# Latent attention layer with layer norm, rotary embedding and output projection

A Trainium2 kernel in raw Bass, and a series of changes to it. Each change is traced through the code, then its result is given.

`prepare` writes rearranged weights to DRAM scratch, and `layer` then walks four batches and eight head pairs in double steps of eight blocks, each block holding one long and one short query tile for two heads. Tensor fills the two `ring` slots with scores, Vector's `minimum` moves them into `probs` with a row minimum, and Scalar's `exponent` applies the exponential in place. Tensor then transposes the probabilities into `turn`, Scalar and Vector split them into high and low parts, and Tensor weighs the latent values into `u_ps` and projects them into `o_ps`, which `accumulate` adds to `acc`. Sync and Pool bring in weights and inputs and apply the rotary steps. Each engine has its own queue, and semaphores with running counts over all batches order the work between and within queues.

## The inputs

The reference program's inputs, by name, type and shape:

~~~text
L0_attn_x: float32 [4, 1024, 256]
L0_attn_W_kvd: float32 [256, 64]
L0_attn_b_kvd: float32 [64]
L0_attn_W_ku: float32 [64, 2048]
L0_attn_b_ku: float32 [2048]
L0_attn_W_vu: float32 [64, 2048]
L0_attn_b_vu: float32 [2048]
L0_attn_W_kr: float32 [64, 1024]
L0_attn_b_kr: float32 [1024]
L0_attn_W_qd: float32 [256, 192]
L0_attn_b_qd: float32 [192]
L0_attn_W_qu: float32 [192, 2048]
L0_attn_b_qu: float32 [2048]
L0_attn_W_qr: float32 [192, 1024]
L0_attn_b_qr: float32 [1024]
L0_attn_W_o: float32 [2048, 256]
L0_attn_b_o: float32 [256]
L0_ffn_weight: float32 [256, 256]
L0_ffn_bias: float32 [256]
~~~

## The kernel

This version passes the check below. Parts that the changes do not touch are left out, as marked.

~~~python
from contextlib import ExitStack
import numpy as np
import concourse.bass as bass
from concourse import mybir
F32 = mybir.dt.float32
F32R = mybir.dt.float32r
BF16 = mybir.dt.bfloat16
ACT = mybir.ActivationFunctionType
ALU = mybir.AluOpType
AX = mybir.AxisListType
ds = bass.ds
P = 128
NB, SEQ, HID = 4, 1024, 256
NH, HD, RD = 16, 128, 64
KVC, QC = 64, 192
NT = SEQ // P
HALF = SEQ // 2
PAIRS = NH // 2
SCALE = float(np.float32(1.0 / np.sqrt(HD + RD)))
EPS = 1e-5
MASKED = 1.0e30
LONG_SHORT = tuple((NT - 1 - n, n) for n in range(NT // 2))
BLOCKS = len(LONG_SHORT)
SCORE_ITEMS = 4
GROUPS = 5
assert all((long + 2) // 2 + (short + 2) // 2 == GROUPS for long, short in LONG_SHORT)
ROPE_K, QUERY_X, QUERY_Y = range(3)
PROJ_ITEMS = 3
ROPE_OPS, HI_OPS = 10, 4
LN_STEPS = 9
PROLOGUE = (("transpose", 0), ("transpose", 1), ("down", 0), ("down", 1), ("project", ROPE_K), ("project", QUERY_X),
            ("project", QUERY_Y), ("linear", 0), ("linear", 1), ("ku_bias", 0), ("natural", 0))
NEXT_PAIR = {(0, 1): [("project", ROPE_K)], (0, 3): [("project", QUERY_X)], (1, 1): [("project", QUERY_Y)]}
Y_BLOCK = 1
NEXT_READY = {(1, 3): [("transpose", 0)], (2, 1): [("transpose", 1)], (2, 3): [("down", 0)], (3, 1): [("down", 1)],
              (5, 3): [("linear", 0)], (6, 1): [("linear", 1)], (7, 3): [("ku_bias", 0), ("natural", 0)]}
MIDDLE, NEXT_BATCH, FINAL = range(3)
def inserted(kind, n, x):
    if kind == FINAL and n >= BLOCKS:
        return []
    return NEXT_PAIR.get((n % BLOCKS, x), []) + (NEXT_READY.get((n, x), []) if kind == NEXT_BATCH else [])
def ring_items(kind):
    items = []
    for n in range(2 * BLOCKS):
        for x in range(SCORE_ITEMS):
            items.append(("score", x, n))
            items += [(what, k, n) for what, k in inserted(kind, n, x)]
    return items
RING_ITEMS = {kind: ring_items(kind) for kind in (MIDDLE, NEXT_BATCH, FINAL)}
STEP_ITEMS = BLOCKS * SCORE_ITEMS + PROJ_ITEMS
BATCH_ITEMS = PAIRS * STEP_ITEMS + len(PROLOGUE) - PROJ_ITEMS
assert STEP_ITEMS * 2 == len(RING_ITEMS[MIDDLE]) and BATCH_ITEMS % 2 == 0
assert BATCH_ITEMS == (PAIRS // 2 - 1) * len(RING_ITEMS[MIDDLE]) + len(RING_ITEMS[NEXT_BATCH])
WQ = 2 * 2 * P
WK = P
WP_COLS = 2 * WQ + 2 * WK
WV_COLS = 2 * 2 * HID
def build(nc, x, W_kvd, b_kvd, W_ku, b_ku, W_vu, b_vu, W_kr, b_kr, W_qd, b_qd, W_qu, b_qu, W_qr, b_qr,
          W_o, b_o, W_ffn, b_ffn, cos_t, sin_t, out):
    wp_dram = nc.dram_tensor("wp_scratch", (PAIRS, P, WP_COLS), F32R).ap()
    wv_dram = nc.dram_tensor("wv_scratch", (PAIRS, P, WV_COLS), F32R).ap()
    with ExitStack() as ctx:
        def sb(name, shape, dt=F32):
            return ctx.enter_context(nc.sbuf_tensor(name, shape, dt))
        T = dict(
# ... lines 66 to 78 left out
def prepare(nc, T, W_kvd, b_kvd, W_ku, b_ku, W_vu, b_vu, W_kr, b_kr, W_qd, b_qd, W_qu, b_qu, W_qr, b_qr,
            W_o, b_o, W_ffn, b_ffn, cos_t, sin_t, wp_dram, wv_dram):
    with ExitStack() as ctx:
        ctx.enter_context(nc.allow_non_contiguous_dma(reason="biases as columns: a few thousand elements, once"))
        def sb(name, shape, dt=F32):
            return ctx.enter_context(nc.sbuf_tensor(name, shape, dt))
        def sem(name):
            return ctx.enter_context(nc.semaphore(name))
# ... lines 87 to 97 left out
        QA, QB, VU, KU = (slice(i * P, (i + 1) * P) for i in range(4))
        KU_BKU = slice(3 * P + 64, 4 * P + 1)
# ... lines 100 to 109 left out
        turn_ps = [ctx.enter_context(nc.psum_tensor(f"turn_ps{i}", [P, 2, 4 * P], F32)) for i in range(2)]
        fold_ps = ctx.enter_context(nc.psum_tensor("fold_ps", [P, 2, 512], F32))
        bias_ps = ctx.enter_context(nc.psum_tensor("bias_ps", [P, 512], F32))
        ffn_ps = ctx.enter_context(nc.psum_tensor("ffn_ps", [P, 512], F32))
# ... lines 114 to 124 left out
        CONST_DMAS = 2 + 2 + 3 + 2 + 1 + 4
        WHOLE_DMAS = 3 + 3 + 2 + 1
        TURN_DMAS = 4
        TURNS = PAIRS // 2
        AHEAD = 2
# ... lines 130 to 132 left out
            def load(turn):
                heads = ds(turn * (4 * HD), 4 * HD)
                for to, source in ((qu_a, W_qu[0:P, heads]), (qu_b, W_qu[P:QC, heads]), (ku, W_ku[:, heads]), (vu, W_vu[:, heads])):
                    sp.dma_start(to[:, :], source).then_inc(turn_loaded, 16)
            def store(p, i):
                sp.wait_ge(lo_ready, p * 3 + (3 + 3 * AHEAD))
                sp.dma_start(wp_dram[ds(p, 1)].rearrange("a p c -> p (a c)").bitcast(F32), wp_parts[i][:, :].bitcast(F32)).then_inc(parts_stored[i], 16)
                sp.dma_start(wv_dram[ds(p, 1)].rearrange("a p c -> p (a c)").bitcast(F32),
                             wv_parts[i][:, :, :, :].rearrange("p a b c -> p (a b c)").bitcast(F32)).then_inc(parts_stored[i], 16)
# ... lines 142 to 165 left out
            def load(to, source):
                pool.dma_start(to, source).then_inc(const_loaded, 16)
# ... lines 168 to 185 left out
            def turn(i, g):
                for h in range(2):
                    columns = slice((i * 2 + h) * HD, (i * 2 + h + 1) * HD)
                    to = turn_ps[i][:, h, :]
                    if h == 0 and i == 0:
                        pe.wait_ge(turn_loaded, g * (16 * TURN_DMAS) + 16 * TURN_DMAS)
                    pe.transpose(to[:, QA], qu_a[:, columns], ident[:, :])
                    for half in range(2):
                        for where, raw in ((QB, qu_b), (VU, vu), (KU, ku)):
                            mm = pe.transpose(to[:, where][:, half * 64:half * 64 + 64], raw[:, columns], ident[0:64, 0:64])
                    mm.then_inc(turned_ps_full, 1)
# ... lines 197 to 225 left out
            def load(to, source):
                act.dma_start(to, source).then_inc(whole_loaded, 16)
# ... lines 228 to 307 left out
def wq_flat(w):
    return w[:, :, :, :].rearrange("p a b c -> p (a b c)")
def layer(nc, T, x, wp_dram, wv_dram, out):
    with ExitStack() as ctx:
        def sb(name, shape, dt=F32):
            return ctx.enter_context(nc.sbuf_tensor(name, shape, dt))
        def sem(name):
            return ctx.enter_context(nc.semaphore(name))
# ... lines 316 to 344 left out
        ring = [ctx.enter_context(nc.psum_tensor(f"ring{i}", [P, SEQ], F32)) for i in range(2)]
        turn = [ctx.enter_context(nc.psum_tensor(f"turn{i}", [P, 512], F32)) for i in range(2)]
        u_ps = ctx.enter_context(nc.psum_tensor("u_ps", [P, 512], F32))
        o_ps = ctx.enter_context(nc.psum_tensor("o_ps", [P, 2, HID], F32))
# ... lines 349 to 365 left out
        SPREAD_DMAS = 4
        SWAP_DMAS = 4
        class At:
            def __init__(self, b, j, kind=MIDDLE, first=False):
                self.b = b
                self.kind, self.first = kind, first
                self.opening = first and isinstance(b, int) and b == 0
                self.item = b * BATCH_ITEMS + j * (2 * STEP_ITEMS) + len(PROLOGUE)
                self.pair = j * 2
                self.step = b * PAIRS + j * 2
                self.block = b * (PAIRS * BLOCKS) + j * (2 * BLOCKS)
                self.blocks = 2 * BLOCKS + (2 if kind == FINAL else 0)
            def now(self, n):
                return n < 2 * BLOCKS
            def before(self, n):
                return (n >= 1 or not self.opening) and n <= 2 * BLOCKS
            def past(self, n):
                return n >= 2 or not self.opening
            def next_pair(self, n):
                return 0 if self.kind == NEXT_BATCH and n >= BLOCKS else self.pair + n // BLOCKS + 1
            def has_next(self, n):
                return self.now(n) and not (self.kind == FINAL and n >= BLOCKS)
        def item_of(at, entry):
            return RING_ITEMS[at.kind].index(entry)
        def slot_of(i):
            return (len(PROLOGUE) + i) % 2
        def groups_of(n):
            return [(w, qt, kt, min(2, qt + 1 - kt)) for w, qt in enumerate(LONG_SHORT[n % BLOCKS])
                    for kt in range(0, qt + 1, 2)]
        def long_groups(n):
            return sum(w == 0 for w, *_ in groups_of(n))
        def probs_of(n, w, h):
            long, short = LONG_SHORT[n % BLOCKS]
            return probs[n % 2][h][:, (long + 1) * P * w:][:, 0:((long, short)[w] + 1) * P]
        @block.sync
        def _(sp):
            def swap(m, which):
                if which == 0:
                    sp.wait_ge(evacuated, m * PROJ_ITEMS + ROPE_K + 1)
                else:
                    sp.wait_ge(evacuated, m * PROJ_ITEMS + PROJ_ITEMS)
                    sp.wait_ge(rope_step, m * ROPE_OPS + 3)
                for rows, source in ((0, k_rope if which == 0 else q_y), (64, k_rope if which == 0 else q_x)):
                    for a, b in ((rows, rows + 32), (rows + 32, rows)):
                        sp.dma_start(swapped[a:a + 32, :], source[b:b + 32, :]).then_inc(swap_done, 16)
            def load_wp(pair, projected=None):
                if projected is not None:
                    sp.wait_ge(ring_full, projected)
                sp.dma_start(wp[:, :].bitcast(F32), wp_dram[ds(pair, 1)].rearrange("a p c -> p (a c)").bitcast(F32)).then_inc(wp_loaded, 16)
            def load_wv(pair, slot, blocks_done=None):
                if blocks_done is not None:
                    sp.wait_ge(acc_ready, blocks_done * 2)
                sp.dma_start(wv[slot][:, :, :, :].rearrange("p a b c -> p (a b c)").bitcast(F32),
                             wv_dram[ds(pair, 1)].rearrange("a p c -> p (a c)").bitcast(F32)).then_inc(wv_loaded, 16)
            def stack(b):
                sp.wait_ge(down_lo, b * 2 + 2)
                for rows, part in ((slice(0, 64), qb_kv_hi), (slice(64, P), qb_kv_lo)):
                    sp.dma_start(kv_stack[rows, :].bitcast(F32), part[64:P, :].bitcast(F32)).then_inc(stacked, 16)
                    sp.dma_start(qb_stack[rows, :].bitcast(F32), part[0:64, :].bitcast(F32)).then_inc(stacked, 16)
            def spread_keys(slot, blocks_done=None):
                if blocks_done is not None:
                    sp.wait_ge(min_ready, blocks_done * SCORE_ITEMS)
                for keys, part in ((k_hi[slot], qb_kv_hi), (k_lo[slot], qb_kv_lo)):
                    sp.dma_start(keys[0][0:64, :].bitcast(F32), part[64:P, :].bitcast(F32)).then_inc(keys_spread[slot], 16)
                    sp.dma_start(keys[1][64:P, :].bitcast(F32), part[64:P, :].bitcast(F32)).then_inc(keys_spread[slot], 16)
            def store(b):
                sp.wait_ge(acc_ready, (b + 1) * (PAIRS * BLOCKS * 2))
                sp.dma_start(out[ds(b, 1)].rearrange("a (t p) d -> p (a t) d", p=P), acc[:, :, :]).then_inc(stored, 16)
            def double_step(at):
                for slot in range(2):
                    n = slot * BLOCKS
                    if not at.has_next(n):
                        continue
                    m = at.step + slot + 1
                    if at.kind == NEXT_BATCH and slot == 1:
                        stack(at.b + 1)
                        spread_keys(0, at.block + BLOCKS)
                    if not at.opening and at.first and slot == 0:
                        spread_keys(1, at.block)
                    swap(m, 0)
                    swap(m, 1)
                    if not at.opening and at.first and slot == 0:
                        store(at.b - 1)
                    if not (at.kind == FINAL):
                        after = 0 if at.kind == NEXT_BATCH and slot == 0 else 1 if at.kind == NEXT_BATCH else at.pair + slot + 2
                        load_wp(after, at.item + item_of(at, ("project", QUERY_Y, n + Y_BLOCK)) + 1)
                    load_wv(at.next_pair(n), 1 - slot, None if at.opening and slot == 0 else at.block + n)
            load_wp(0)
            load_wv(0, 0)
# ... lines 455 to 459 left out
            load_wp(1, len(PROLOGUE))
            double_step(At(0, 0, first=True))
            with sp.Fori(0, NB - 1) as b:
                with sp.Fori(1, PAIRS // 2 - 1) as j:
                    double_step(At(b, j))
                double_step(At(b, PAIRS // 2 - 1, NEXT_BATCH))
                double_step(At(b + 1, 0, first=True))
            with sp.Fori(1, PAIRS // 2 - 1) as j:
                double_step(At(NB - 1, j))
            double_step(At(NB - 1, PAIRS // 2 - 1, FINAL))
            store(NB - 1)
            sp.wait_ge(stored, 16 * NB)
        @block.gpsimd
        def _(pool):
            def rope(m, slot):
                done = [m * ROPE_OPS]
                def step(to, a, b, op, *waits):
                    if not (isinstance(done[0], int) and done[0] == 0):
                        pool.wait_ge(rope_step, done[0])
                    for semaphore, value in waits:
                        pool.wait_ge(semaphore, value)
                    pool.tensor_tensor(to, a, b, op).then_inc(rope_step, 1)
                    done[0] = done[0] + 1
# ... lines 483 to 496 left out
            def load_x(b):
                pool.dma_start(x_sb[:, :, :], x[ds(b, 1)].rearrange("a (t p) d -> p (a t) d", p=P)).then_inc(x_loaded, 16)
            def residual(b):
                pool.wait_ge(xn_ready, b + 1)
                for t in range(NT):
                    pool.tensor_tensor(x_sb[:, t, :], x_sb[:, t, :], T["bias_out"][:, :], ALU.add).then_inc(residual_ready, 1)
            def double_step(at):
                for slot in range(2):
                    if at.kind == NEXT_BATCH and slot == 1:
                        residual(at.b + 1)
                    if at.has_next(slot * BLOCKS):
                        rope(at.step + slot + 1, 1 - slot)
            def load_next_x(b):
                pool.wait_ge(acc_ready, b * (PAIRS * BLOCKS * 2) + BLOCKS * 2)
                load_x(b + 1)
            load_x(0)
            residual(0)
            rope(0, 0)
            double_step(At(0, 0, first=True))
            with pool.Fori(0, NB - 1) as b:
                load_next_x(b)
                with pool.Fori(1, PAIRS // 2 - 1) as j:
                    double_step(At(b, j))
                double_step(At(b, PAIRS // 2 - 1, NEXT_BATCH))
                double_step(At(b + 1, 0, first=True))
            with pool.Fori(1, PAIRS // 2 - 1) as j:
                double_step(At(NB - 1, j))
            double_step(At(NB - 1, PAIRS // 2 - 1, FINAL))
        @block.scalar
        def _(act):
            def leave(what, k, item, slot, b, pair):
# ... lines 528 to 541 left out
            def leave_after(at, n, x):
                for what, k in inserted(at.kind, n, x):
                    item = item_of(at, (what, k, n))
                    leave(what, k, at.item + item, slot_of(item), at.b + 1, at.next_pair(n))
            def square_root(b):
                act.wait_ge(ln_step, b * LN_STEPS + 4)
                act.activation(root[:, :], var_eps[:, :], ACT.Sqrt).then_inc(root_ready, 1)
            def natural_high(b):
                act.wait_ge(nat_left, b + 1)
                act.activation(kv_nat[:, :, 0:KVC], nat_full, ACT.Identity).then_inc(nat_hi, 1)
            def high_keys(m, slot):
                act.wait_ge(rope_step, m * ROPE_OPS + 3)
                for h, rows in ((1, slice(0, 64)), (0, slice(64, P))):
                    act.activation(k_hi[slot][h][rows, :], k_rope[rows, :], ACT.Identity).then_inc(hi_step, 1)
            def high_queries(m, h, slot):
                act.wait_ge(rope_step, m * ROPE_OPS + 7 + h)
                act.activation(q_hi[slot][h][:, :], (q_x, q_y)[h][:, :], ACT.Identity).then_inc(hi_step, 1)
            def exponent(at, n, x):
                h, w = divmod(x, 2)
                act.wait_ge(min_ready, (at.block + n) * SCORE_ITEMS + x + 1)
                p = probs_of(n, w, h)
                r = (n * SCORE_ITEMS + x) % 8
                act.activation(p, p, ACT.Exp, scale=-1.0, bias=row_min[:, r:r + 1],
                               accum_out=row_sum[:, n % 4, w, h:h + 1]).then_inc(exp_ready, 1)
            def turned_high(at, n, g):
                width, r = groups_of(n)[g][3] * 2 * P, n * GROUPS + g
                act.wait_ge(turn_full, (at.block + n) * GROUPS + g + 1)
                act.activation(probs_hi[:, r % 4, 0:width], turn[r % 2][:, 0:width], ACT.Identity).then_inc(turned_hi, 1)
            def u_high(at, n, w):
                act.wait_ge(u_full, (at.block + n) * 2 + w + 1)
                act.activation(u_hi[w][:, :], u_ps[:, 0:2 * P], ACT.Identity).then_inc(u_hi_ready, 1)
            def double_step(at):
                for n in range(at.blocks):
                    now, before = at.now(n), at.before(n)
                    m, slot = at.step + n // BLOCKS + 1, 1 - n // BLOCKS
                    if before:
                        for g in range(3):
                            turned_high(at, n - 1, g)
                    if now:
                        exponent(at, n, 0)
                        exponent(at, n, 1)
                        leave_after(at, n, 1)
                    if before:
                        turned_high(at, n - 1, 3)
                        if long_groups(n - 1) == 3:
                            u_high(at, n - 1, 0)
                        turned_high(at, n - 1, 4)
                        if long_groups(n - 1) == 4:
                            u_high(at, n - 1, 0)
                    if now:
                        exponent(at, n, 2)
                        exponent(at, n, 3)
                        leave_after(at, n, 3)
                    if before:
                        u_high(at, n - 1, 1)
                    if at.first and n == 0:
                        natural_high(at.b)
                    if at.has_next(n):
                        if n % BLOCKS == 1:
                            high_keys(m, slot)
                        if n % BLOCKS == 2:
                            high_queries(m, 0, slot)
                            high_queries(m, 1, slot)
                    if at.kind == NEXT_BATCH and n == 0:
                        square_root(at.b + 1)
            square_root(0)
            for item, (what, k) in enumerate(PROLOGUE):
                leave(what, k, item, item % 2, 0, 0)
                if (what, k) == ("project", QUERY_Y):
                    high_keys(0, 0)
            high_queries(0, 0, 0)
            high_queries(0, 1, 0)
            double_step(At(0, 0, first=True))
            with act.Fori(0, NB - 1) as b:
                with act.Fori(1, PAIRS // 2 - 1) as j:
                    double_step(At(b, j))
                double_step(At(b, PAIRS // 2 - 1, NEXT_BATCH))
                double_step(At(b + 1, 0, first=True))
            with act.Fori(1, PAIRS // 2 - 1) as j:
                double_step(At(NB - 1, j))
            double_step(At(NB - 1, PAIRS // 2 - 1, FINAL))
        @block.vector
        def _(dve):
            def ln_moments(b):
                dve.wait_ge(x_loaded, b * 16 + 16)
                for t in range(NT):
                    last = dve.bn_stats(stats[:, t, :], x_sb[:, t, :])
                last.then_inc(ln_step, 1)
                dve.wait_ge(ln_step, b * LN_STEPS + 1)
                mean, diff, squares = (moments[:, i, :] for i in range(3))
                dve.tensor_tensor(mean, stats[:, :, 1], stats[:, :, 4], ALU.add)
                dve.tensor_tensor(diff, stats[:, :, 1], stats[:, :, 4], ALU.subtract)
                dve.tensor_tensor(squares, stats[:, :, 2], stats[:, :, 5], ALU.add).then_inc(ln_step, 1)
                dve.wait_ge(ln_step, b * LN_STEPS + 2)
                dve.tensor_scalar(mean, mean, 0.5, None, ALU.mult)
                dve.tensor_tensor(diff, diff, diff, ALU.mult)
                dve.tensor_scalar(squares, squares, 1.0 / HID, EPS, ALU.mult, ALU.add).then_inc(ln_step, 1)
                dve.wait_ge(ln_step, b * LN_STEPS + 3)
                dve.scalar_tensor_tensor(out=var_eps[:, :], in0=diff, scalar=0.25, in1=squares, op0=ALU.mult,
                                         op1=ALU.add).then_inc(ln_step, 1)
            def ln_normalize(b):
                dve.wait_ge(root_ready, b + 1)
                dve.reciprocal(rstd[:, :], root[:, :]).then_inc(ln_step, 1)
                dve.wait_ge(ln_step, b * LN_STEPS + 5)
                dve.tensor_tensor(newton[:, :], rstd[:, :], rstd[:, :], ALU.mult).then_inc(ln_step, 1)
                dve.wait_ge(ln_step, b * LN_STEPS + 6)
                dve.tensor_tensor(newton[:, :], newton[:, :], var_eps[:, :], ALU.mult).then_inc(ln_step, 1)
                dve.wait_ge(ln_step, b * LN_STEPS + 7)
                dve.tensor_scalar(newton[:, :], newton[:, :], -0.5, 1.5, ALU.mult, ALU.add).then_inc(ln_step, 1)
                dve.wait_ge(ln_step, b * LN_STEPS + 8)
                dve.tensor_tensor(rstd[:, :], rstd[:, :], newton[:, :], ALU.mult).then_inc(ln_step, 1)
                dve.wait_ge(ln_step, b * LN_STEPS + LN_STEPS)
                for t in range(NT):
                    last = dve.tensor_scalar(xn[:, t, :], x_sb[:, t, :], moments[:, 0, t:t + 1], rstd[:, t:t + 1],
                                             ALU.subtract, ALU.mult)
                last.then_inc(xn_ready, 1)
            def leave(what, k, item, slot, b):
                if what == "down":
                    dve.wait_ge(down_hi, b * 2 + k + 1)
                    dve.tensor_tensor((qa_lo, qb_kv_lo)[k][:, :], (down_a, down_b)[k], (qa_hi, qb_kv_hi)[k][:, :].bitcast(F32),
                                      ALU.subtract).then_inc(down_lo, 1)
                elif what == "ku_bias":
                    if not isinstance(b, int):
                        dve.wait_ge(min_ready, b * (PAIRS * BLOCKS * SCORE_ITEMS))
                    dve.wait_ge(ring_full, item + 1)
                    dve.tensor_tensor(c_t[:, :, :], ring[slot][:, 0:NT * NH].rearrange("p (t h) -> p t h", h=NH),
                                      T["c0"][:, :].unsqueeze(1).to_broadcast([P, NT, NH]), ALU.add).then_inc(c_ready, 1)
                elif what == "linear":
                    dve.wait_ge(residual_ready, b * NT + NT)
                    dve.wait_ge(ring_full, item + 1)
                    some = slice(k * NT // 2, (k + 1) * NT // 2)
                    dve.tensor_tensor(x_sb[:, some, :], ring[slot][:, :].rearrange("p (t n) -> p t n", n=HID), x_sb[:, some, :],
                                      ALU.add).then_inc(linear_ready, 1)
            def leave_after(at, n, x):
                for what, k in inserted(at.kind, n, x):
                    item = item_of(at, (what, k, n))
                    leave(what, k, at.item + item, slot_of(item), at.b + 1)
            def natural_low(b):
                dve.wait_ge(nat_hi, b + 1)
                dve.tensor_tensor(kv_nat[:, :, KVC:2 * KVC], nat_full, kv_nat[:, :, 0:KVC].bitcast(F32), ALU.subtract).then_inc(nat_ready, 1)
            def minimum(at, n, x):
                h, w = divmod(x, 2)
                qt = LONG_SHORT[n % BLOCKS][w]
                item, keys, r = item_of(at, ("score", x, n)), (qt + 1) * P, (n * SCORE_ITEMS + x) % 8
                if at.first and n == 0 and x == 0:
                    dve.wait_ge(c_ready, at.b + 1)
                dve.wait_ge(ring_full, at.item + item + 1)
                dve.tensor_scalar(probs_of(n, w, h), ring[slot_of(item)][:, 0:keys],
                                  c_t[:, qt, ds((at.pair + n // BLOCKS) * 2 + h, 1)], 3.0e38, ALU.subtract, ALU.min,
                                  accum_out=row_min[:, r:r + 1]).then_inc(min_ready, 1)
            def turned_low(at, n, g):
                width, r = groups_of(n)[g][3] * 2 * P, n * GROUPS + g
                dve.wait_ge(turned_hi, (at.block + n) * GROUPS + g + 1)
                dve.tensor_tensor(probs_lo[:, r % 4, 0:width], turn[r % 2][:, 0:width],
                                  probs_hi[:, r % 4, 0:width].bitcast(F32), ALU.subtract).then_inc(turned_ready, 1)
            def u_low(at, n, w):
                dve.wait_ge(u_hi_ready, (at.block + n) * 2 + w + 1)
                dve.tensor_tensor(u_lo[w][:, :], u_ps[:, 0:2 * P], u_hi[w][:, :].bitcast(F32), ALU.subtract).then_inc(u_ready, 1)
            def accumulate(at, n, w):
                qt, done = LONG_SHORT[n % BLOCKS][w], (at.block + n) * 2 + w + 1
                inv = row_inv[:, n % 4, w, :]
                dve.reciprocal(inv, row_sum[:, n % 4, w, :]).then_inc(inv_ready, 1)
                start = acc
                if at.first and 0 <= n < BLOCKS:
                    start = x_sb
                    if n == 0 and w == 0:
                        dve.wait_ge(linear_ready, at.b * 2 + 2)
                        if not at.opening:
                            dve.wait_ge(stored, at.b * 16)
                dve.wait_ge(inv_ready, done)
                dve.wait_ge(o_full, done)
                dve.scalar_tensor_tensor(out=acc[:, qt, :], in0=o_ps[:, 0, :], scalar=inv[:, 0:1],
                                         in1=start[:, qt, :], op0=ALU.mult, op1=ALU.add).then_inc(acc_half, 1)
                dve.wait_ge(acc_half, done)
                dve.scalar_tensor_tensor(out=acc[:, qt, :], in0=o_ps[:, 1, :], scalar=inv[:, 1:2],
                                         in1=acc[:, qt, :], op0=ALU.mult, op1=ALU.add).then_inc(acc_ready, 1)
            def low_keys(m, slot):
                for h, rows in ((1, slice(0, 64)), (0, slice(64, P))):
                    dve.wait_ge(hi_step, m * HI_OPS + 2 - h)
                    dve.tensor_tensor(k_lo[slot][h][rows, :], k_rope[rows, :], k_hi[slot][h][rows, :].bitcast(F32),
                                      ALU.subtract).then_inc(k_lo_ready, 1)
            def double_step(at):
                for n in range(at.blocks):
                    now, before, past = at.now(n), at.before(n), at.past(n)
                    if past:
                        accumulate(at, n - 2, 0)
                    if before:
                        turned_low(at, n - 1, 0)
                    if now:
                        minimum(at, n, 0)
                    if before:
                        turned_low(at, n - 1, 1)
                    if now:
                        minimum(at, n, 1)
                        leave_after(at, n, 1)
                    if at.kind == NEXT_BATCH and n == 0:
                        ln_moments(at.b + 1)
                    if at.kind == NEXT_BATCH and n == 1:
                        ln_normalize(at.b + 1)
                    if before:
                        turned_low(at, n - 1, 2)
                    if past:
                        accumulate(at, n - 2, 1)
                    if before:
                        turned_low(at, n - 1, 3)
                        if long_groups(n - 1) == 3:
                            u_low(at, n - 1, 0)
                    if now:
                        minimum(at, n, 2)
                    if before:
                        turned_low(at, n - 1, 4)
                        if long_groups(n - 1) == 4:
                            u_low(at, n - 1, 0)
                    if now:
                        minimum(at, n, 3)
                        leave_after(at, n, 3)
                    if before:
                        u_low(at, n - 1, 1)
                    if at.first and n == 0:
                        natural_low(at.b)
                    if at.has_next(n) and n % BLOCKS == 2:
                        low_keys(at.step + n // BLOCKS + 1, 1 - n // BLOCKS)
            ln_moments(0)
            ln_normalize(0)
            for item, (what, k) in enumerate(PROLOGUE):
                leave(what, k, item, item % 2, 0)
            low_keys(0, 0)
            double_step(At(0, 0, first=True))
            with dve.Fori(0, NB - 1) as b:
                with dve.Fori(1, PAIRS // 2 - 1) as j:
                    double_step(At(b, j))
                double_step(At(b, PAIRS // 2 - 1, NEXT_BATCH))
                double_step(At(b + 1, 0, first=True))
            with dve.Fori(1, PAIRS // 2 - 1) as j:
                double_step(At(NB - 1, j))
            double_step(At(NB - 1, PAIRS // 2 - 1, FINAL))
        @block.tensor
        def _(pe):
            def wait_read(what, k, b, step, blocks):
                if what == "score":
                    pe.wait_ge(min_ready, blocks * SCORE_ITEMS + k + 1)
                elif what == "project":
                    pe.wait_ge(evacuated, step * PROJ_ITEMS + k + 1)
                elif what == "transpose":
                    pe.wait_ge(xnt_ready, b * 2 + k + 1)
                elif what == "down":
                    pe.wait_ge(down_hi, b * 2 + k + 1)
                elif what == "linear":
                    pe.wait_ge(linear_ready, b * 2 + k + 1)
                elif what == "ku_bias":
                    pe.wait_ge(c_ready, b + 1)
                else:
                    pe.wait_ge(nat_left, b + 1)
            def slot_left(at, item):
                if item >= 2:
                    what, k, n = RING_ITEMS[at.kind][item - 2]
                    wait_read(what, k, at.b + 1, at.step + n // BLOCKS + 1, at.block + n)
                elif at.first:
                    what, k = PROLOGUE[item - 2]
                    wait_read(what, k, at.b, None, None)
                else:
                    wait_read("score", SCORE_ITEMS - 2 + item, None, None, at.block - 1)
            def fill(what, k, slot, b, step, first_pair):
                to = ring[slot]
# ... lines 806 to 851 left out
            def fill_after(at, n, x):
                for what, k in inserted(at.kind, n, x):
                    item = item_of(at, (what, k, n))
                    slot_left(at, item)
                    fill(what, k, slot_of(item), at.b + 1, at.step + n // BLOCKS + 1, at.kind == NEXT_BATCH and n >= BLOCKS)
            def scores(at, n, x, c):
                h, w = divmod(x, 2)
                qt, slot, item = LONG_SHORT[n % BLOCKS][w], n // BLOCKS, item_of(at, ("score", x, n))
                s = slot_of(item)
                if c == 0:
                    slot_left(at, item)
                queries = slice(qt * P, (qt + 1) * P)
                qh, ql = q_hi[slot][h][:, queries], q_lo[slot][h][:, queries]
                kh, kl = k_hi[slot][h], k_lo[slot][h]
                width = max(256, min(HALF, (qt + 1) * P - c * HALF))
                cols = slice(c * HALF, c * HALF + width)
                to = ring[s][:, cols]
                pe.matmul(to, qh, kh[:, cols], start=True, stop=False)
                last_half = qt * P // HALF == c
                if last_half:
                    pe.matmul(ring[s][:, queries], ident_bf[:, :], mask_bf[:, :], start=False, stop=False)
                pe.matmul(to, qh, kl[:, cols], start=False, stop=False)
                mm = pe.matmul(to, ql, kh[:, cols], start=False, stop=True)
                if last_half:
                    mm.then_inc(ring_full, 1)
            def turn_group(at, n, g):
                w, qt, first_kt, tiles = groups_of(n)[g]
                r = n * GROUPS + g
                if first_kt == 0:
                    pe.wait_ge(exp_ready, (at.block + n) * SCORE_ITEMS + 3 + w)
                for t in range(tiles):
                    for h in range(2):
                        kt = first_kt + t
                        mm = pe.transpose(turn[r % 2][:, (2 * t + h) * P:(2 * t + h + 1) * P],
                                          probs_of(n, w, h)[:, kt * P:(kt + 1) * P], ident[:, :])
                mm.then_inc(turn_full, 1)
            def weigh_group(at, n, g):
                w, qt, first_kt, tiles = groups_of(n)[g]
                r = n * GROUPS + g
                if at.first and n == 0 and g == 0:
                    pe.wait_ge(nat_ready, at.b + 1)
                if first_kt == 0 and w == 1:
                    pe.wait_ge(u_ready, (at.block + n) * 2 + 1)
                pe.wait_ge(turned_ready, (at.block + n) * GROUPS + g + 1)
                for t in range(tiles):
                    kt, cols = first_kt + t, slice(t * 2 * P, (t + 1) * 2 * P)
                    pe.matmul(u_ps[:, 0:2 * P], kv_nat[:, kt, :], probs_hi[:, r % 4, cols], start=(kt == 0), stop=False)
                    mm = pe.matmul(u_ps[:, 0:2 * P], kv_nat[:, kt, :], probs_lo[:, r % 4, cols], start=False, stop=(kt == qt))
                if kt == qt:
                    mm.then_inc(u_full, 1)
            def output(at, n, w):
                count = (at.block + n) * 2 + w
                slot = n // BLOCKS % 2
                if n % BLOCKS == 0 and w == 0:
                    pe.wait_ge(wv_loaded, (at.step + n // BLOCKS) * 16 + 16)
                pe.wait_ge(u_ready, count + 1)
                if not (at.opening and n == 0 and w == 0):
                    pe.wait_ge(acc_ready, count)
                for h in range(2):
                    hi, lo = u_hi[w][:, h * P:(h + 1) * P], u_lo[w][:, h * P:(h + 1) * P]
                    w_hi, w_lo = wv[slot][:, h, 0, :], wv[slot][:, h, 1, :]
                    pe.matmul(o_ps[:, h, :], hi, w_hi, start=True, stop=False)
                    pe.matmul(o_ps[:, h, :], lo, w_hi, start=False, stop=False)
                    mm = pe.matmul(o_ps[:, h, :], hi, w_lo, start=False, stop=True)
                mm.then_inc(o_full, 1)
            def head_ready(at, n, h):
                step, slot = at.step + n // BLOCKS, n // BLOCKS
                if at.first and h == 0:
                    pe.wait_ge(keys_spread[slot], at.b * (16 * SPREAD_DMAS) + 16 * SPREAD_DMAS)
                pe.wait_ge(rope_step, step * ROPE_OPS + ROPE_OPS - 1 + h)
                pe.wait_ge(hi_step, step * HI_OPS + HI_OPS - 1 + h)
                pe.wait_ge(k_lo_ready, step * 2 + 2)
            def double_step(at):
                for n in range(at.blocks):
                    now, before, past = at.now(n), at.before(n), at.past(n)
                    if now:
                        if n % BLOCKS == 0:
                            head_ready(at, n, 0)
                        scores(at, n, 0, 0)
                    if before:
                        turn_group(at, n - 1, 0)
                    if now:
                        scores(at, n, 0, 1)
                    if before:
                        turn_group(at, n - 1, 1)
                    if now:
                        scores(at, n, 1, 0)
                    if past:
                        output(at, n - 2, 1)
                    if before:
                        weigh_group(at, n - 1, 0)
                        turn_group(at, n - 1, 2)
                        weigh_group(at, n - 1, 1)
                    if now:
                        fill_after(at, n, 1)
                        if n % BLOCKS == 0:
                            head_ready(at, n, 1)
                        scores(at, n, 2, 0)
                    if before:
                        turn_group(at, n - 1, 3)
                        weigh_group(at, n - 1, 2)
                    if now:
                        scores(at, n, 2, 1)
                    if before:
                        turn_group(at, n - 1, 4)
                        weigh_group(at, n - 1, 3)
                    if now:
                        scores(at, n, 3, 0)
                        fill_after(at, n, 3)
                    if before:
                        weigh_group(at, n - 1, 4)
                        output(at, n - 1, 0)
            for item, (what, k) in enumerate(PROLOGUE):
                if item >= 2:
                    wait_read(*PROLOGUE[item - 2], 0, 0, None)
                fill(what, k, item % 2, 0, 0, True)
            double_step(At(0, 0, first=True))
            with pe.Fori(0, NB - 1) as b:
                with pe.Fori(1, PAIRS // 2 - 1) as j:
                    double_step(At(b, j))
                double_step(At(b, PAIRS // 2 - 1, NEXT_BATCH))
                double_step(At(b + 1, 0, first=True))
            with pe.Fori(1, PAIRS // 2 - 1) as j:
                double_step(At(NB - 1, j))
            double_step(At(NB - 1, PAIRS // 2 - 1, FINAL))
_INS = ["L0_attn_x", "L0_attn_W_kvd", "L0_attn_b_kvd", "L0_attn_W_ku", "L0_attn_b_ku", "L0_attn_W_vu", "L0_attn_b_vu",
        "L0_attn_W_kr", "L0_attn_b_kr", "L0_attn_W_qd", "L0_attn_b_qd", "L0_attn_W_qu", "L0_attn_b_qu", "L0_attn_W_qr",
        "L0_attn_b_qr", "L0_attn_W_o", "L0_attn_b_o", "L0_ffn_weight", "L0_ffn_bias"]
def rope_tables():
    steps = np.arange(0, RD, 2, dtype=np.float32) / np.float32(RD)
    inv_freq = np.float32(1.0) / np.power(np.float32(10000.0), steps, dtype=np.float32)
    angle = np.arange(SEQ, dtype=np.float32)[None, :] * inv_freq[:, None]
    cos, sin = np.cos(angle), np.sin(angle)
    return np.concatenate([cos] * 4, 0), np.concatenate([-sin, sin, -sin, sin], 0)
def kernel(**inputs):
# ... lines 987 to 992 left out
    for name, a in given:
        a = np.ascontiguousarray(a)
        arrays[f"in_{name}"] = a
        args.append(nc.dram_tensor(f"in_{name}", a.shape, mybir.dt.from_np(a.dtype), kind="ExternalInput").ap())
    out = nc.dram_tensor("out_0", (NB, SEQ, HID), F32, kind="ExternalOutput").ap()
# ... lines 998 to 1001 left out
~~~

## The check

Each version is built for the chip and then run in the instruction-level simulator with its race detector on. The run must end, and the outputs must be finite and agree with the reference within bounds. A version can fail by a data race (a PSUM bank conflict among them), a semaphore race, a deadlock, NaN or inf, wrong values, a read of memory that it has not written, or a refusal by the build. The simulator fills memory that was never written with NaN and refuses most reads of bytes that still belong to an earlier tile.

## Change 1, to the kernel above

~~~diff
--- before.py
+++ after.py
@@ -572,30 +572,36 @@
                 act.activation(u_hi[w][:, :], u_ps[:, 0:2 * P], ACT.Identity).then_inc(u_hi_ready, 1)
             def double_step(at):
                 for n in range(at.blocks):
-                    now, before = at.now(n), at.before(n)
+                    now, before, past = at.now(n), at.before(n), at.past(n)
                     m, slot = at.step + n // BLOCKS + 1, 1 - n // BLOCKS
                     if before:
-                        for g in range(3):
-                            turned_high(at, n - 1, g)
+                        turned_high(at, n - 1, 0)
+                    if past:
+                        u_high(at, n - 2, 1)
+                    if at.first and n == 1:
+                        natural_high(at.b)
+                    if before:
+                        turned_high(at, n - 1, 1)
                     if now:
                         exponent(at, n, 0)
+                    if before:
+                        turned_high(at, n - 1, 2)
+                    if now:
                         exponent(at, n, 1)
                         leave_after(at, n, 1)
                     if before:
                         turned_high(at, n - 1, 3)
                         if long_groups(n - 1) == 3:
                             u_high(at, n - 1, 0)
-                        turned_high(at, n - 1, 4)
-                        if long_groups(n - 1) == 4:
-                            u_high(at, n - 1, 0)
                     if now:
                         exponent(at, n, 2)
                         exponent(at, n, 3)
+                    if before:
+                        turned_high(at, n - 1, 4)
+                    if now:
                         leave_after(at, n, 3)
-                    if before:
-                        u_high(at, n - 1, 1)
-                    if at.first and n == 0:
-                        natural_high(at.b)
+                    if before and long_groups(n - 1) == 4:
+                        u_high(at, n - 1, 0)
                     if at.has_next(n):
                         if n % BLOCKS == 1:
                             high_keys(m, slot)
@@ -723,42 +729,43 @@
             def double_step(at):
                 for n in range(at.blocks):
                     now, before, past = at.now(n), at.before(n), at.past(n)
+                    if before:
+                        turned_low(at, n - 1, 0)
                     if past:
                         accumulate(at, n - 2, 0)
-                    if before:
-                        turned_low(at, n - 1, 0)
+                        u_low(at, n - 2, 1)
+                    if at.first and n == 1:
+                        natural_low(at.b)
                     if now:
                         minimum(at, n, 0)
                     if before:
                         turned_low(at, n - 1, 1)
                     if now:
                         minimum(at, n, 1)
+                    if before:
+                        turned_low(at, n - 1, 2)
+                    if past:
+                        accumulate(at, n - 2, 1)
+                    if now:
                         leave_after(at, n, 1)
                     if at.kind == NEXT_BATCH and n == 0:
                         ln_moments(at.b + 1)
                     if at.kind == NEXT_BATCH and n == 1:
                         ln_normalize(at.b + 1)
-                    if before:
-                        turned_low(at, n - 1, 2)
-                    if past:
-                        accumulate(at, n - 2, 1)
+                    if now:
+                        minimum(at, n, 2)
                     if before:
                         turned_low(at, n - 1, 3)
                         if long_groups(n - 1) == 3:
                             u_low(at, n - 1, 0)
                     if now:
-                        minimum(at, n, 2)
+                        minimum(at, n, 3)
                     if before:
                         turned_low(at, n - 1, 4)
                         if long_groups(n - 1) == 4:
                             u_low(at, n - 1, 0)
                     if now:
-                        minimum(at, n, 3)
                         leave_after(at, n, 3)
-                    if before:
-                        u_low(at, n - 1, 1)
-                    if at.first and n == 0:
-                        natural_low(at.b)
                     if at.has_next(n) and n % BLOCKS == 2:
                         low_keys(at.step + n // BLOCKS + 1, 1 - n // BLOCKS)
             ln_moments(0)
@@ -890,8 +897,8 @@
                 r = n * GROUPS + g
                 if at.first and n == 0 and g == 0:
                     pe.wait_ge(nat_ready, at.b + 1)
-                if first_kt == 0 and w == 1:
-                    pe.wait_ge(u_ready, (at.block + n) * 2 + 1)
+                if first_kt == 0 and not (at.opening and n == 0 and w == 0):
+                    pe.wait_ge(u_ready, (at.block + n) * 2 + w)
                 pe.wait_ge(turned_ready, (at.block + n) * GROUPS + g + 1)
                 for t in range(tiles):
                     kt, cols = first_kt + t, slice(t * 2 * P, (t + 1) * 2 * P)
@@ -930,6 +937,9 @@
                         scores(at, n, 0, 0)
                     if before:
                         turn_group(at, n - 1, 0)
+                    if past:
+                        output(at, n - 2, 0)
+                        weigh_group(at, n - 2, 4)
                     if now:
                         scores(at, n, 0, 1)
                     if before:
@@ -952,15 +962,12 @@
                         weigh_group(at, n - 1, 2)
                     if now:
                         scores(at, n, 2, 1)
+                        scores(at, n, 3, 0)
                     if before:
                         turn_group(at, n - 1, 4)
                         weigh_group(at, n - 1, 3)
                     if now:
-                        scores(at, n, 3, 0)
                         fill_after(at, n, 3)
-                    if before:
-                        weigh_group(at, n - 1, 4)
-                        output(at, n - 1, 0)
             for item, (what, k) in enumerate(PROLOGUE):
                 if item >= 2:
                     wait_read(*PROLOGUE[item - 2], 0, 0, None)
~~~

The change moves the end of each block's `u_ps` work and `output(..., 0)` one block later, reorders three queues to match, and widens the `u_ready` wait in `weigh_group`. Two things are to be checked: whether `u_high` and `u_low` finish reading `u_ps` before `weigh_group` restarts it, and whether the waits on `u_full`, `u_hi_ready`, `u_ready` and `acc_ready` form no cycle between queues.

Let B be a block's running index. `u_low` waits for `u_hi_ready` at 2B + w + 1, which `u_high` increments, and itself raises `u_ready` to 2B + w + 1. `weigh_group` restarts `u_ps` at `start=(kt == 0)`, and every such group but the very first waits for `u_ready` at 2B + w. That count is the preceding half's `u_low`, so both readers have finished.

Now let B be block n - 2, handled in block n. `output(at, n - 2, 0)` asks `u_ready` 2B + 1 and `acc_ready` 2B, and `weigh_group(at, n - 2, 4)` asks its `turned_low`; Vector issues all of these in block n - 1. The group's `u_full` serves `u_high(at, n - 2, 1)`, which in block n stands behind only `turned_high(at, n - 1, 0)`, whose turn is already issued. `turn_group(at, n - 1, 1)`, which rewrites that group's `turn` tile, stands behind the moved `weigh_group`, and from the second batch on `natural_high` rewrites `kv_nat` behind that `u_high`, so after the last group has read it. `accumulate(at, n - 2, 0)` gives `acc_ready` 2B + 1 and `u_low` gives `u_ready` 2B + 2, exactly what the later `output(at, n - 2, 1)` asks.

`minimum` 3 is fed by `scores(at, n, 3, 0)` before group 4 is turned. In `FINAL`, block 9 runs the remaining `past` work. No wait closes a circle.

Verdict: it passes the check.

Result: the version passed the check.

## Change 2, to the kernel above

~~~diff
--- before.py
+++ after.py
@@ -585,17 +585,15 @@
                         turned_high(at, n - 1, 3)
                         if long_groups(n - 1) == 3:
                             u_high(at, n - 1, 0)
-                        turned_high(at, n - 1, 4)
-                        if long_groups(n - 1) == 4:
-                            u_high(at, n - 1, 0)
                     if now:
                         exponent(at, n, 2)
                         exponent(at, n, 3)
+                    if before:
+                        turned_high(at, n - 1, 4)
+                    if now:
                         leave_after(at, n, 3)
-                    if before:
-                        u_high(at, n - 1, 1)
-                    if at.first and n == 0:
-                        natural_high(at.b)
+                    if before and long_groups(n - 1) == 4:
+                        u_high(at, n - 1, 0)
                     if at.has_next(n):
                         if n % BLOCKS == 1:
                             high_keys(m, slot)
@@ -723,10 +721,13 @@
             def double_step(at):
                 for n in range(at.blocks):
                     now, before, past = at.now(n), at.before(n), at.past(n)
+                    if before:
+                        turned_low(at, n - 1, 0)
                     if past:
                         accumulate(at, n - 2, 0)
-                    if before:
-                        turned_low(at, n - 1, 0)
+                        u_low(at, n - 2, 1)
+                    if at.first and n == 1:
+                        natural_low(at.b)
                     if now:
                         minimum(at, n, 0)
                     if before:
@@ -747,18 +748,13 @@
                         if long_groups(n - 1) == 3:
                             u_low(at, n - 1, 0)
                     if now:
-                        minimum(at, n, 2)
+                        minimum(at, n, 3)
                     if before:
                         turned_low(at, n - 1, 4)
                         if long_groups(n - 1) == 4:
                             u_low(at, n - 1, 0)
                     if now:
-                        minimum(at, n, 3)
                         leave_after(at, n, 3)
-                    if before:
-                        u_low(at, n - 1, 1)
-                    if at.first and n == 0:
-                        natural_low(at.b)
                     if at.has_next(n) and n % BLOCKS == 2:
                         low_keys(at.step + n // BLOCKS + 1, 1 - n // BLOCKS)
             ln_moments(0)
@@ -890,8 +886,8 @@
                 r = n * GROUPS + g
                 if at.first and n == 0 and g == 0:
                     pe.wait_ge(nat_ready, at.b + 1)
-                if first_kt == 0 and w == 1:
-                    pe.wait_ge(u_ready, (at.block + n) * 2 + 1)
+                if first_kt == 0 and not (at.opening and n == 0 and w == 0):
+                    pe.wait_ge(u_ready, (at.block + n) * 2 + w)
                 pe.wait_ge(turned_ready, (at.block + n) * GROUPS + g + 1)
                 for t in range(tiles):
                     kt, cols = first_kt + t, slice(t * 2 * P, (t + 1) * 2 * P)
~~~

The change edits the order and set of calls in Scalar's and Vector's `double_step` and widens the `u_ready` wait in `weigh_group`, leaving Tensor's `double_step` as it was. Two things are to be checked: whether Vector issues all `SCORE_ITEMS` calls of `minimum` in each block, and whether Scalar issues the `u_high` and `natural_high` on which `u_low` and `natural_low` wait.

`SCORE_ITEMS` is 4, and `exponent(at, n, x)` waits for `min_ready` at four per earlier block plus x + 1. In the edited Vector body the call that was `minimum(at, n, 2)` now reads `minimum(at, n, 3)`, and the later `minimum(at, n, 3)` is gone. A block therefore issues items 0, 1 and 3.

In block 0 item 3 supplies the third increment. `exponent(at, 0, 2)` waits for exactly 3 and is released. Item 2 is h = 1, w = 0, so its `p` is columns 0 to 1023 of `probs[0][1]`, while item 3 wrote columns 1024 to 1151. Scalar thus applies the exponential to bytes that the missing `minimum` was to write, and it takes its bias from column 2 of `row_min`, unwritten as well.

On Scalar the edit also drops `u_high(at, n - 1, 1)` and `natural_high`. `natural_low` in block 1 would wait for a `nat_hi` that is never incremented. That stall comes second: block 0's `exponent` needs only the three increments of Vector's block 0 and reads unwritten memory first.

Verdict: it reads memory that it has not written, or goes out of bounds.

Result: the version read memory that it had not written, or went out of bounds.

~~~text
RuntimeError: Attempt to read data for sbuf tensor probs01 (id: 87) accessed memory that's uninitialized
~~~

## Change 3, to the kernel above

~~~diff
--- before.py
+++ after.py
@@ -936,11 +936,12 @@
                         turn_group(at, n - 1, 1)
                     if now:
                         scores(at, n, 1, 0)
+                    if before:
+                        weigh_group(at, n - 1, 0)
+                        turn_group(at, n - 1, 2)
                     if past:
                         output(at, n - 2, 1)
                     if before:
-                        weigh_group(at, n - 1, 0)
-                        turn_group(at, n - 1, 2)
                         weigh_group(at, n - 1, 1)
                     if now:
                         fill_after(at, n, 1)
~~~

The change moves `weigh_group(at, n - 1, 0)` and `turn_group(at, n - 1, 2)` ahead of `output(at, n - 2, 1)` in the Tensor queue. Two things are to be checked: whether the earlier `weigh_group` overwrites `u_ps` only after `u_high` and `u_low` of block `n - 2` have read it, and whether its wait on `turned_ready` can be met before `output(at, n - 2, 1)` has issued.

Let B be block n - 2. Vector issues `u_low(at, n - 2, 1)` at the end of block n - 1, and it waits for `u_hi_ready` at 2B + 2, so `u_high` has read `u_ps` by then. Later in Vector come `accumulate(at, n - 2, 0)`, which itself waits on `inv_ready` and `acc_half` from Vector instructions behind that `u_low`, and `turned_low(at, n - 1, 0)`. The moved `weigh_group(at, n - 1, 0)` waits for that last one's `turned_ready`. The Trainium skill, "PSUM — Partial Sum Buffer", calls Vector's queue strict FIFO and says engine-attached updates fire on completion. Both reads of `u_ps` therefore precede the restart.

That `turned_low` needs `turn_group(at, n - 1, 0)`, already issued in block n, and `o_full` 2B + 1 from `output(at, n - 2, 0)`, issued in block n - 1. Neither needs `output(at, n - 2, 1)`. That call then finds `u_ready` 2B + 2 and `acc_ready` 2B + 1 supplied. It reads `u_hi[1]` and `u_lo[1]` and writes `o_ps`, a different 2 KiB bank from `u_ps`, so the open sum survives.

Verdict: it passes the check.

Result: the version passed the check.
